# A change to a kernel

A Trainium2 kernel in raw Bass. Each change is traced through the code before it is run; then its result is given, and at the end why.

## The inputs

From the reference program:

~~~python
kernel_name = 'mk_adaln_d2_jaxref_r8_2ec0ef'
~~~

The reference program's inputs, by name, type and shape:

~~~text
L0_attn_x: float32 [8, 256, 512]
L0_attn_A_log: float32 [512, 16]
L0_attn_D: float32 [512]
L0_attn_x_proj_w: float32 [48, 512]
L0_attn_dt_proj_w: float32 [512, 16]
L0_attn_dt_proj_b: float32 [512]
L0_ffn_Wg: float32 [1376, 512]
L0_ffn_Wu: float32 [1376, 512]
L0_ffn_Wd: float32 [512, 1376]
L0_ffn_ag: float32 [1376]
L0_ffn_au: float32 [1376]
L0_ffn_ad: float32 [512]
L0_c: float32 [8, 512]
L0_wmod: float32 [512, 3072]
L1_attn_wq: float32 [512, 512]
L1_attn_wk: float32 [512, 512]
L1_attn_wv: float32 [512, 512]
L1_attn_wo: float32 [512, 512]
L1_ffn_w12: float32 [1024, 512]
L1_ffn_b12: float32 [1024]
L1_ffn_w3: float32 [512, 512]
L1_ffn_b3: float32 [512]
L1_c: float32 [8, 512]
L1_wmod: float32 [512, 3072]
~~~

## The kernel

This version passes the check below. Parts that the changes do not touch are left out, as marked.

~~~python
from contextlib import ExitStack
import numpy as np
from concourse import mybir
F32 = mybir.dt.float32
F32R = mybir.dt.float32r
BF16 = mybir.dt.bfloat16
I32 = mybir.dt.int32
ALU = mybir.AluOpType
ACT = mybir.ActivationFunctionType
AX = mybir.AxisListType
NB, T, D = 8, 256, 512
P = 128
KT = D // P
TT = T // P
NS, DTR = 16, 16
XPR = DTR + 2 * NS
INTER = 1376
MI = (INTER + P - 1) // P
LAST = INTER - (MI - 1) * P
GU = 2 * INTER
W0C = KT * GU + MI * D
EPS = 1e-5
HALF = 2
DR, WR, GR, HR = 2, 3, 2, 3
W0S = 2048
NH = NS // HALF
H, HD = 32, 16
# ... lines 28 to 34 stand in the diff
            ("wmod", 4), ("w0", 4), ("wmod", 5)] + [("w0", j) for j in range(5, W0N)]
SA, CA, GA, SB, CB, GB = range(6)
class Signal:
    def __init__(self, nc, ctx, name, per, ahead=0):
        self.sem = ctx.enter_context(nc.semaphore(name))
        self.per, self.ahead = per, ahead
    def at(self, b, k, back=0):
        return b * self.per + (self.ahead + k - back * self.per)
def wait(eng, signal, b, k):
    eng.wait_ge(signal.sem, signal.at(b, k))
def before(eng, signal, b, k):
    if not (isinstance(b, int) and b == 0):
        eng.wait_ge(signal.sem, signal.at(b, k, back=1))
def program(nc, io, out):
    scratch = lambda n, s: nc.dram_tensor(n, s, F32, kind="Internal").ap()
    scr = {
# ... lines 51 to 55 left out
        "qk": scratch("s_qk", (2, 2, D, T)),
    }
    with ExitStack() as ctx:
        w0 = ctx.enter_context(nc.sbuf_tensor("w0", [P, W0C], F32R))
        flag = ctx.enter_context(nc.sbuf_tensor("flag", [1, 1], I32))
        prologue(nc, io, scr, w0, flag)
        whole_weights(nc, io, scr, w0, flag)
        layer0(nc, io, scr, w0, flag)
    layer1(nc, io, scr, out)
def prologue(nc, io, scr, w0, flag):
    with ExitStack() as ctx:
        sb = lambda n, s, d=F32: ctx.enter_context(nc.sbuf_tensor(n, s, d))
        sem = lambda n: ctx.enter_context(nc.semaphore(n))
        wm = sb("wm", [P, 4, KT, 2 * D])
        raw = sb("raw", [P, 3, W0S])
# ... lines 71 to 82 left out
        pr = ctx.enter_context(nc.psum_tensor("pr", [P, 6, D], F32))
        pc = ctx.enter_context(nc.psum_tensor("pc", [P, 24, NB], F32))
        px = ctx.enter_context(nc.psum_tensor("px", [P, D], F32))
# ... lines 86 to 88 left out
        silu_c, rows_ps, rows_sb, cols_ps, cols_sb, step, stored = (
            sem(n) for n in ("silu_c", "rows_ps", "rows_sb", "cols_ps", "cols_sb", "mod_step", "stored"))
        rounded, compared, counted, sum_ps, flagged = (
            sem(n) for n in ("rounded", "compared", "counted", "sum_ps", "flagged"))
        block = ctx.enter_context(nc.Block())
        w0_cols = lambda j: slice(W0S * j, min(W0S * (j + 1), W0C))
        w0_len = lambda j: min(W0S, W0C - W0S * j)
        @block.sync
        def _(sp):
            sp.dma_start(cT[:], io["cT"]).then_inc(c_in, 16)
            sp.dma_start(ident[:], io["ident"]).then_inc(c_in, 16)
            def wmod(j):
                if j >= 4:
                    sp.wait_ge(rows_ps, j - 3)
                l, g = j // 3, j % 3
                sp.dma_start(wm[:, j % 4], io[f"wmod{l}"][:, :, g * 2 * D:(g + 1) * 2 * D]
                             ).then_inc(wm_in[j % 4], 16)
            def weights(j):
                if j >= 3:
                    sp.wait_ge(compared, j - 2)
                sp.dma_start(raw[:, j % 3, 0:w0_len(j)], io["w0"][:, w0_cols(j)]).then_inc(raw_in[j % 3], 16)
            for what, j in ARRIVALS:
                (wmod if what == "wmod" else weights)(j)
                if (what, j) == ("wmod", 2):
                    sp.dma_start(adr[:], io["ad"].partition_broadcast(NB)).then_inc(v_in, 16)
                    sp.dma_start(b3r[:], io["b3"].partition_broadcast(NB)).then_inc(v_in, 16)
            for l in range(2):
                sp.wait_ge(rows_sb, 6 * (l + 1))
                if l == 0:
                    sp.dma_start(scr["rows"][0], gated[:, 0]).then_inc(stored, 16)
                else:
                    sp.dma_start(scr["rows"][1], rows[:, 1, GA]).then_inc(stored, 16)
                    sp.dma_start(scr["rows"][2], rows[:, 1, GB]).then_inc(stored, 16)
                    sp.dma_start(scr["rows"][3], gated[:, 1]).then_inc(stored, 16)
                sp.wait_ge(cols_sb, l + 1)
                sp.dma_start(scr["cols"][l].rearrange("b p c -> p b c"), cols[:, l]).then_inc(stored, 16)
            sp.wait_ge(stored, 16 * 6)
        @block.scalar
        def _(act):
            act.wait_ge(c_in, 32)
            act.activation(scT[:], cT[:], ACT.Silu).then_inc(silu_c, 1)
            for j in range(W0N):
                act.wait_ge(raw_in[j % 3], 16 * (j // 3 + 1))
                act.copy(w0[:, w0_cols(j)], raw[:, j % 3, 0:w0_len(j)]).then_inc(rounded, 1)
        @block.tensor
        def _(pe):
            pe.wait_ge(c_in, 32)
            pe.wait_ge(silu_c, 1)
            for j in range(6):
                l = j // 3
                pe.wait_ge(wm_in[j % 4], 16 * (j // 4 + 1))
                if j >= 3:
                    pe.wait_ge(rows_sb, 2 * (j - 2))
                for g in range(2):
                    for k in range(KT):
                        ins = pe.matmul(pr[0:NB, 2 * (j % 3) + g, :], scT[:, l, k, :],
                                        wm[:, j % 4, k, g * D:(g + 1) * D], start=(k == 0), stop=(k == KT - 1))
                ins.then_inc(rows_ps, 1)
                if j % 3 == 2:
                    pe.wait_ge(rows_sb, 6 * (l + 1))
                    if l == 1:
                        pe.wait_ge(cols_sb, 1)
                    for m in range(24):
                        ins = pe.transpose(pc[:, m, :], rows[:, l, m // KT, (m % KT) * P:(m % KT + 1) * P],
                                           ident[0:NB, 0:NB])
                    ins.then_inc(cols_ps, 1)
            pe.wait_ge(counted, 3)
            pe.matmul(px[0:1, 0:1], inexact[:, W0N:W0N + 1], ones[:], start=True, stop=True).then_inc(sum_ps, 1)
        @block.vector
        def _(dve):
# ... lines 159 to 191 left out
            def check(j):
                dve.wait_ge(rounded, j + 1)
                src = raw[:, j % 3, 0:w0_len(j)]
# ... lines 195 to 204 left out
def whole_weights(nc, io, scr, w0, flag):
    with ExitStack() as ctx:
        copied = ctx.enter_context(nc.semaphore("w0_copied"))
        block = ctx.enter_context(nc.Block())
        @block.sync
        def _(sp):
            with sp.register("sp_inexact") as reg:
                sp.reg_load(reg, flag[0:1, 0:1])
                n_inexact = sp.snap(reg)
                with sp.If(n_inexact != 0):
                    sp.dma_start(scr["w0"], io["w0"]).then_inc(copied, 16)
                    sp.wait_ge(copied, 16)
                    sp.dma_start(w0[:].bitcast(F32), scr["w0"]).then_inc(copied, 16)
                    sp.wait_ge(copied, 32)
def layer0(nc, io, scr, w0, flag):
    with ExitStack() as ctx:
        sb = lambda n, s, d=F32: ctx.enter_context(nc.sbuf_tensor("l0_" + n, s, d))
        S = lambda n, per, ahead=0: Signal(nc, ctx, "l0_" + n, per, ahead)
# ... lines 223 to 257 left out
        xr = sb("xr", [P, TT, D])
        h2 = xr[:].rearrange("p a (c t) -> p (a c) t", c=2)
        x1 = sb("x1", [P, TT, D])
# ... lines 261 to 268 left out
        tp = ctx.enter_context(nc.psum_tensor("tp", [P, TT, D], F32))
        ys = ctx.enter_context(nc.psum_tensor("ys", [P, KT, T], F32))
        gu = ctx.enter_context(nc.psum_tensor("gu", [P, GR, 2, T], F32))
        op = ctx.enter_context(nc.psum_tensor("op", [P, TT, D], F32))
# ... lines 273 to 307 left out
        block = ctx.enter_context(nc.Block())
        late = MI - 2
        tiles_of = [([], []), ([], []), ([], [0]), ([1], [2]), ([3], [4]), ([5], [6]), ([7], []), ([8], [])]
        inputs = (("stats1", 0), ("norm1", 1), ("features", 2), ("proj", 3), ("z", 3), ("softplus", 4), ("log", 5), ("dt", 6), ("first", 7))
        def body(bo, bs, bf, bp, part):
            for c in range(CH):
                if bs is not None:
                    part("scan", bs, c)
                if c == 0:
                    if bo is not None:
                        part("keep", bo, 0)
                    if bf is not None:
                        part("gate", bf, 0)
                if c == 1 and bf is not None:
                    part("norm2", bf, 0)
                if c < 2 and bo is not None:
                    part("inner", bo, late + c)
                if c == 2 and bo is not None:
                    part("out", bo, 0)
                if bf is not None:
                    for m in tiles_of[c][0]:
                        part("inner", bf, m)
                if bs is not None:
                    part("after", bs, c)
                if c == 1 and bo is not None:
                    part("last", bo, 0)
                if bf is not None:
                    if c == 0:
                        part("x1", bf, 0)
                    if c == 1:
                        part("h2", bf, 0)
                    for m in tiles_of[c][1]:
                        part("inner", bf, m)
                if bp is not None:
                    for name, at in inputs:
                        if at == c:
                            part(name, bp, 0)
        def whole(eng, part):
            for name, at in inputs:
                part(name, 0, 0)
            body(None, 0, None, 1, part)
            body(None, 1, 0, 2, part)
            with eng.Fori(2, NB - 1) as b:
                body(b - 2, b, b - 1, b + 1, part)
            body(NB - 3, NB - 1, NB - 2, None, part)
            body(NB - 2, None, NB - 1, None, part)
            body(NB - 1, None, None, None, part)
        @block.sync
        def _(sp):
            for t, s in ((xpw, "xpw"), (dtw, "dtw"), (vecs, "vecs"), (A, "A_log"), (ident, "ident")):
                sp.dma_start(t[:], io[s]).then_inc(const_in.sem, 16)
            for s in (x2_out, *bc_in):
                sp.sem_inc(s.sem, s.ahead)
            def broadcast_bc(b, h):
                before(sp, w_ready, b, (h + 1) * KT)
                for t, o in ((Bb, 0), (Cb, NS)):
                    sp.dma_start(t[:, h].rearrange("p n t -> p (n t)"),
                                 scr["bc"][o + h * NH:o + (h + 1) * NH, :]
                                 .rearrange("n t -> (n t)").partition_broadcast(P)
                                 ).then_inc(bc_in[h].sem, 16)
            def part(step, b, i):
                if step == "stats1":
                    before(sp, dt_ready, b, 1)
                    sp.dma_start(xa[:], io["x"][b].rearrange("(t p) d -> p t d", p=P)
                                 ).then_inc(xa_in.sem, 16)
                    before(sp, h_ready, b, 1)
                    sp.dma_start(colA[:], scr["cols"][0, b]).then_inc(colA_in.sem, 16)
                elif step == "proj":
                    wait(sp, xp_ready, b, 1)
                    before(sp, bc_in[1], b, 32)
                    sp.dma_start(scr["bc"], xp[DTR:XPR, :]).then_inc(bc_out.sem, 16)
                    wait(sp, bc_out, b, 16)
                    broadcast_bc(b, 0)
                elif step == "scan" and i == 0:
                    broadcast_bc(b, 1)
                elif step == "inner" and i == 1:
                    sp.wait_ge(x2_ready.sem, x2_ready.at(b, 0))
                    sp.dma_start(rowG[:], scr["rows"][0, b].partition_broadcast(P)
                                 ).then_inc(rowG_in.sem, 16)
                elif step == "after" and i == 2:
                    before(sp, h2_ready, b, 1)
                    sp.dma_start(xr[:], io["x"][b].rearrange("(t p) d -> p t d", p=P)
                                 ).then_inc(xr_in.sem, 16)
                    before(sp, h2f_ready, b, 1)
                    sp.dma_start(colB[:], scr["cols"][0, b]).then_inc(colB_in.sem, 16)
                elif step == "out":
                    wait(sp, x2_ready, b, 1)
                    sp.dma_start(scr["x2"][b].rearrange("(t p) d -> p t d", p=P), xo[:]
                                 ).then_inc(x2_out.sem, 16)
            whole(sp, part)
            sp.wait_ge(x2_out.sem, x2_out.at(NB - 1, 16))
        @block.gpsimd
        def _(pool):
# ... lines 401 to 410 left out
            def low(b, m):
                r, s = rows_of(m), m % HR
                wait(pool, hhh_ready, b, m + 1)
                pool.tensor_tensor(hhl[0:r, s], hh[0:r, s], hhh[0:r, s].bitcast(F32),
                                   ALU.subtract).then_inc(hhl_ready.sem, 1)
            def part(step, b, i):
                if step == "stats1":
                    rsqrt(b, 0, mv1, ve1, rs1)
                elif step == "x1":
                    rsqrt(b, 1, mv2, ve2, rs2)
                elif step == "h2":
                    wait(pool, h2f_ready, b, 1)
                    pool.tensor_tensor(h2l[:], h2, h2h[:].bitcast(F32), ALU.subtract).then_inc(h2_ready.sem, 1)
                elif step == "after" and i == 2:
                    before(pool, yT_ps, b, 1)
                    wait(pool, colB_in, b, 16)
                    before(pool, yd_ready, b, 1)
                    pool.tensor_tensor(gD[:], vecs[:, KT:2 * KT], colB[:, GA * KT:(GA + 1) * KT], ALU.mult
                                       ).then_inc(gD_ready.sem, 1)
                    wait(pool, gD_ready, b, 1)
                    pool.tensor_tensor(yt[:], hT[:], gD[:].unsqueeze(2).broadcast_to([P, KT, T]), ALU.mult
                                       ).then_inc(yd_ready.sem, 1)
                elif step == "log":
                    wait(pool, um_ready, b, 1)
                    pool.tensor_tensor(e[:], e[:], u[:], ALU.subtract).then_inc(c_ready.sem, 1)
                    wait(pool, c_ready, b, 1)
                    pool.tensor_tensor(zr[:], zr[:], e[:], ALU.add).then_inc(zc_ready.sem, 1)
                elif step == "inner" and i > 0:
                    low(b, i - 1)
                elif step == "last":
                    low(b, MI - 1)
            whole(pool, part)
        @block.scalar
        def _(act):
# ... lines 445 to 458 left out
            def high(b, m):
# ... lines 460 to 462 left out
                act.copy(hhh[0:r, s], hh[0:r, s]).then_inc(hhh_ready.sem, 1)
            def part(step, b, i):
                if step == "features":
# ... lines 466 to 474 left out
                elif step == "proj":
# ... lines 476 to 478 left out
                    act.copy(xp[:], tp[0:XPR, 0, 0:T]).then_inc(xp_ready.sem, 1)
# ... lines 480 to 492 left out
                elif step == "keep":
                    wait(act, x1_ready, b, 1)
                    act.wait_ge(x2_out.sem, x2_out.at(b, 0))
                    act.copy(xo[:], x1[:]).then_inc(kept.sem, 1)
# ... lines 497 to 501 left out
                elif step == "first":
# ... lines 503 to 515 left out
                elif step == "inner":
# ... lines 517 to 521 left out
                    if i > 0:
                        high(b, i - 1)
                elif step == "last":
                    high(b, MI - 1)
            whole(act, part)
        @block.vector
        def _(dve):
# ... lines 529 to 537 left out
            def stats(b, j, src, bn, mv):
# ... lines 539 to 545 left out
            def normalise(b, j, out, src, mv, rs):
                wait(dve, rs_ready[j], b, 1)
                for t in range(TT):
                    ins = dve.tensor_scalar(out[:, t], src[:, t], mv[:, t, 0:1], rs[:, t:t + 1],
                                            ALU.subtract, ALU.mult)
# ... lines 551 to 561 left out
            def part(step, b, i):
                if step == "stats1":
                    wait(dve, xa_in, b, 16)
                    stats(b, 0, xa, bn1, mv1)
                elif step == "norm1":
# ... lines 567 to 578 left out
                elif step == "first":
# ... lines 580 to 601 left out
                elif step == "x1":
# ... lines 603 to 605 left out
                    dve.tensor_tensor(x1[:], xr[:], tp[:], ALU.add).then_inc(x1_ready.sem, 1)
                    wait(dve, x1_ready, b, 1)
                    stats(b, 1, x1, bn2, mv2)
                elif step == "norm2":
                    normalise(b, 1, xr, x1, mv2, rs2)
# ... lines 611 to 628 left out
        @block.tensor
        def _(pe):
# ... lines 631 to 649 left out
            def gate_up(b, m, exact):
# ... lines 651 to 654 left out
                for g in range(2):
                    for k in range(KT):
                        a = k * GU + g * INTER + m * P
                        for part_, last in ((h2h, False), (h2l, k == KT - 1)):
                            wk = w0[:, a:a + r] if exact else w0f[:, a:a + r]
                            hk = part_[:, k] if exact else part_[:, k].bitcast(F32)
                            ins = pe.matmul(gu[0:r, s, g, :], wk, hk, start=(k == 0 and part_ is h2h), stop=last)
                ins.then_inc(gu_ps.sem, 1)
            def project_down(b, m, exact):
# ... lines 664 to 668 left out
                for t in range(TT):
                    ts = slice(t * P, (t + 1) * P)
# ... lines 671 to 678 left out
            def parts(exact):
                def part(step, b, i):
                    if step == "features":
                        wait(pe, xn_ready[0], b, 1)
                        before(pe, z_ready, b, 1)
                        if not (isinstance(b, int) and b < 2):
                            pe.wait_ge(h2f_ready.sem, h2f_ready.at(b, 1, back=2))
                        to_features(xa).then_inc(lnT_ps[0].sem, 1)
                    elif step == "proj":
# ... lines 688 to 698 left out
                    elif step == "gate":
                        sum_states(b, CH - 1)
                        wait(pe, yt_ready, b, 1)
                        wait(pe, z_ready, b, 1 if isinstance(b, int) and b == NB - 1 else 2)
# ... lines 703 to 706 left out
                    elif step == "norm2":
                        wait(pe, xn_ready[1], b, 1)
                        wait(pe, x1_ready, b, 1)
                        to_features(xr).then_inc(lnT_ps[1].sem, 1)
                    elif step == "inner":
                        if i == 0:
                            gate_up(b, 0, exact)
                        if i + 1 < MI:
                            gate_up(b, i + 1, exact)
                        if i >= 2:
                            project_down(b, i - 2, exact)
                    elif step == "last":
                        project_down(b, MI - 2, exact)
                        project_down(b, MI - 1, exact)
                return part
            with pe.register("n_inexact") as reg:
                pe.reg_load(reg, flag[0:1, 0:1])
                n_inexact = pe.snap(reg)
                with pe.If(n_inexact == 0):
# ... lines 726 to 761 stand in the diff
        identb = sb("identb", [P, P], BF16)
        maskb = sb("maskb", [P, P], BF16)
        cs = sb("cs", [P, 2, 2, T])
        b12 = sb("b12", [P, 2 * KT])
        eps = sb("eps", [P, TT])
        mhalf = sb("mhalf", [P, TT])
        one = sb("one", [P, 1])
        scrap = sb("scrap", [P, 1])
        bn = [sb(f"bn{j}", [P, TT, 6]) for j in (1, 2)]
        mv = [sb(f"mv{j}", [P, TT, 2]) for j in (1, 2)]
        ve = [sb(f"ve{j}", [P, TT]) for j in (1, 2)]
        rs = [sb(f"rs{j}", [P, TT]) for j in (1, 2)]
        xa = sb("xa", [P, TT, D])
# ... lines 775 to 778 left out
        raw = work[:, 0:4 * T].rearrange("p (s f t) -> p s f t", s=2, f=2)
        xsin = work[:, 4 * T:8 * T].rearrange("p (s f t) -> p s f t", s=2, f=2)
        rph, rpl = sb("rph", [P, 2, 2, T], F32R), sb("rpl", [P, 2, 2, T], F32R)
        V = sb("V", [P, TT, HP, 3 * HD])
        Qs, Ks = sb("Qs", [P, HP, T], F32R), sb("Ks", [P, HP, T], F32R)
        Pm = work[:].rearrange("p (s r n) -> p s r n", s=PR, r=2)
        PT = sb("PT", [P, TS, 3 * P])
        nm = sb("nm", [P, TT, H])
        sums, rec = sb("sums", [P, TT, H]), sb("rec", [P, TT, H])
        h2h, h2l = sb("h2h", [P, KT, T], F32R), sb("h2l", [P, KT, T], F32R)
        ath, atl = h2h, h2l
        xr = sb("xr", [P, TT, D])
        colB = sb("colB", [P, 24])
        x1 = sb("x1", [P, TT, D])
        fh = sb("fh", [P, 2, T])
# ... lines 794 to 805 stand in the diff
        qs_in, ks_in = S("qs_in", 16 * 6), S("ks_in", 16 * 6)
        out_done = S("out_done", 16, ahead=16)
        bn_done, var_ready = [S(f"bn_done{j}", TT) for j in (1, 2)], [S(f"var_ready{j}", 1) for j in (1, 2)]
        ve_ready, rs_ready = [S(f"ve_ready{j}", 1) for j in (1, 2)], [S(f"rs_ready{j}", 1) for j in (1, 2)]
        xn_ready, lnT_ps = [S(f"xn_ready{j}", 1) for j in (1, 2)], [S(f"lnT_ps{j}", 1) for j in (1, 2)]
        hf_ready, h_ready = S("hf_ready", 1), S("h_ready", 1)
        qk_ps, raw_ready = S("qk_ps", 2 * KT), S("raw_ready", KT)
        sin_ready, cos_ready = S("sin_ready", KT), S("cos_ready", KT)
        rp_ready, rph_ready, rpl_ready = S("rp_ready", KT), S("rph_ready", KT), S("rpl_ready", KT)
        v_ps, v_ready = S("v_ps", 1), S("v_ready", 1)
        s_ps, max_ready, exp_ready = S("s_ps", HP), S("max_ready", HP), S("exp_ready", HP)
        rec_ready, p_ready = S("rec_ready", HP), S("p_ready", HP)
        pT_ps, pT_ready = S("pT_ps", H), S("pT_ready", H)
# ... lines 819 to 825 left out
        block = ctx.enter_context(nc.Block())
        by_side = lambda c: HD ** -0.5 if c < KT // 2 else 1.0
        def body(b, n, part):
            if b is not None:
                for g in range(HP + PR + 1):
                    part("attend", b, g)
                    if g == 0 and n is not None:
                        part("fetch", n, 0)
                    if g == 0 and not (isinstance(b, int) and b == 0):
                        part("down", b - 1, 0)
                    if g == 2:
                        if not (isinstance(b, int) and b == 0):
                            part("out", b - 1, 0)
                        part("load", b, 0)
                    if n is not None and g == 6:
                        part("stats", n, 0)
# ... lines 842 to 852 stand in the diff
            for i in range(2 * KT):
                if n is not None:
                    part("qk", n, i)
                if i == 0 and b is not None:
                    part("xnorm", b, 0)
                if i == 5 and b is not None:
                    part("norm2", b, 0)
                if i == 3 and b is not None:
                    part("h2", b, 0)
                    part("h2_low", b, 0)
            if n is not None:
                part("v", n, 0)
# ... lines 865 to 872 stand in the diff
            body(NB - 1, None, part)
            part("down", NB - 1, 0)
            part("out", NB - 1, 0)
        @block.sync
        def _(sp):
# ... lines 878 to 883 stand in the diff
                stack, arrived = ((Qs, qs_in), (Ks, ks_in))[w]
                before(sp, pv_done, b, H)
                for j in range(3):
                    p0 = 64 * par + HD * j
                    part_ = (j == 2, j == 1)[w]
                    sp.dma_start(stack[p0:p0 + HD].bitcast(F32).rearrange("d g t -> d (g t)"),
                                 scr["qk"][w, int(part_)].rearrange("(d r g) t -> r d (g t)", r=2, d=HD)[par]
                                 ).then_inc(arrived.sem, 16)
            def part(step, b, i):
                if step == "fetch":
                    before(sp, lnT_ps[0], b, 1)
# ... lines 895 to 902 stand in the diff
                    sp.dma_start(rowF[:, 1], scr["rows"][3, b].partition_broadcast(P)).then_inc(rowF1_in.sem, 16)
                elif step == "norm2":
                    wait(sp, oa_ready, b, 1)
                    sp.dma_start(rowF[:, 0], scr["rows"][2, b].partition_broadcast(P)).then_inc(rowF0_in.sem, 16)
                elif step == "qk" and i % 2 == 1:
                    c, s = i // 2, i // 2 % 2
                    w, m = c // 2, c % 2
                    wait(sp, rph_ready, b, c + 1)
                    wait(sp, rpl_ready, b, c + 1)
                    for j, t in enumerate((rph, rpl)):
                        sp.dma_start(scr["qk"][w, j].rearrange("(f m p) t -> m p f t", f=2, p=P)[m],
                                     t[:, s].bitcast(F32)).then_inc(rp_out[s].sem, 16)
                    if c == 2:
                        stacked(b, 0, 0)
                    elif c == 3:
                        stacked(b, 0, 1)
                        stacked(b, 1, 0)
                        stacked(b, 1, 1)
                elif step == "out":
                    wait(sp, xo_ready, b, 1)
                    sp.dma_start(out[b].rearrange("(t p) d -> p t d", p=P), x1[:]).then_inc(out_done.sem, 16)
            loop(sp, part)
            sp.wait_ge(out_done.sem, out_done.at(NB - 1, 16))
        @block.gpsimd
        def _(pool):
# ... lines 928 to 937 left out
            def low(out_, full, high, ready, need, b, k):
                wait(pool, need, b, k)
                pool.tensor_tensor(out_, full, high.bitcast(F32), ALU.subtract).then_inc(ready.sem, 1)
            def part(step, b, i):
                if step == "stats":
                    rsqrt(b, 0)
                elif step == "features":
                    low(hl[:], hf[:], hh[:], h_ready, hf_ready, b, 1)
                elif step == "qk" and i % 2 == 1:
                    c, s = i // 2, i // 2 % 2
                    wait(pool, sin_ready, b, c + 1)
                    pool.tensor_tensor(raw[:, s], raw[:, s], cs[:, c % 2, 0].unsqueeze(1).broadcast_to([P, 2, T]),
                                       ALU.mult).then_inc(cos_ready.sem, 1)
                elif step == "attend" and 1 <= i <= HP:
                    g = i - 1
                    wait(pool, rec_ready, b, g + 1)
                    for q in range(TT):
                        p = Pm[:, g % PR, :, q * P:(1 + 2 * q) * P]
                        ins = pool.tensor_tensor(p, p, rec[:, q, 2 * g:2 * g + 2].unsqueeze(2)
                                                 .broadcast_to([P, 2, (1 + q) * P]), ALU.mult)
                    ins.then_inc(p_ready.sem, 1)
                elif step == "proj":
                    rsqrt(b, 1)
                elif step == "inner" and i == 1:
                    low(fhl[:, 1], fh[:, 1], fhh[:, 1], fhl_ready, fhh_ready, b, 2)
                    wait(pool, rowF1_in, b, 16)
                    wait(pool, xn_ready[1], b, 1)
                    pool.tensor_tensor(x1[:], x1[:], rowF[:, 1].unsqueeze(1).broadcast_to([P, TT, D]),
                                       ALU.add).then_inc(x1b_ready.sem, 1)
                elif step == "inner":
                    low(fhl[:, i % 2], fh[:, i % 2], fhh[:, i % 2], fhl_ready, fhh_ready, b, i + 1)
            loop(pool, part)
        @block.scalar
        def _(act):
            act.wait_ge(const_in.sem, 64)
            act.copy(identb[:], ident[:]).then_inc(set_up.sem, 1)
            act.copy(maskb[:], work[:, 0:P]).then_inc(set_up.sem, 1)
            act.wait_ge(set_up.sem, 6)
            def modulated(src, full, high, col, s, c, ready):
                for k in range(KT):
                    for out_ in (full, high):
                        ins = act.activation(out_[:, k], src[:, k], ACT.Identity,
                                             bias=col[:, s * KT + k:s * KT + k + 1],
                                             scale=col[:, c * KT + k:c * KT + k + 1])
                ins.then_inc(ready.sem, 1)
            def rotated_high(b, c):
                s = c % 2
                if c >= 2:
                    wait(act, rp_out[s], b, 32)
                else:
                    before(act, rp_out[s], b, 64)
                wait(act, rp_ready, b, c + 1)
                act.activation(rph[:, s], raw[:, s], ACT.Copy, scale=by_side(c)).then_inc(rph_ready.sem, 1)
            def inner_high(b, i):
                if i >= 2:
                    wait(act, fdown, b, i - 1)
# ... lines 994 to 1000 stand in the diff
                elif step == "qk" and i % 2 == 1:
                    c, s = i // 2, i // 2 % 2
                    if c >= 2:
                        wait(act, rpl_ready, b, c - 1)
                    elif c == 0:
                        before(act, pT_ps, b, H)
                    wait(act, qk_ps, b, i + 1)
                    act.copy(raw[:, s], bank[:, (i - 1) % 4:(i - 1) % 4 + 2, 0:T]).then_inc(raw_ready.sem, 1)
                    if c > 0:
                        rotated_high(b, c - 1)
                    if c == KT - 1:
                        rotated_high(b, c)
                elif step == "v":
                    wait(act, v_ps, b, 1)
                    before(act, pv_done, b, H)
                    for r in range(2):
                        ins = act.copy(V[:, :, :, 2 * HD * r:2 * HD * r + HD],
# ... lines 1018 to 1033 left out
                elif step == "split":
                    wait(act, pv_done, b, H)
                    act.copy(ath[:], attT).then_inc(ath_ready.sem, 1)
# ... lines 1037 to 1051 left out
        @block.vector
        def _(dve):
            dve.wait_ge(const_in.sem, 64)
            dve.wait_ge(set_up.sem, 6)
            def stats(b, j, src):
# ... lines 1057 to 1059 left out
                dve.tensor_copy(scrap[:], mhalf[:, 0:1])
                for t in range(TT):
                    ins = dve.bn_aggr(mv[j][:, t], bn[j][:, t])
                ins.then_inc(var_ready[j].sem, 1)
            def normalise(b, j, out_, src):
                wait(dve, rs_ready[j], b, 1)
                for t in range(TT):
                    ins = dve.tensor_scalar(out_[:, t], src[:, t], mv[j][:, t, 0:1], rs[j][:, t:t + 1],
                                            ALU.subtract, ALU.mult)
                ins.then_inc(xn_ready[j].sem, 1)
            def rotated_low(b, c):
                s = c % 2
                wait(dve, rph_ready, b, c + 1)
# ... lines 1073 to 1079 stand in the diff
                    normalise(b, 0, xa, xa)
                elif step == "qk" and i % 2 == 1:
                    c, s = i // 2, i // 2 % 2
                    wait(dve, raw_ready, b, c + 1)
                    dve.tensor_tensor(xsin[:, s], raw[:, s], cs[:, c % 2, 1].unsqueeze(1).broadcast_to([P, 2, T]),
                                      ALU.mult).then_inc(sin_ready.sem, 1)
                    if c > 0:
                        rotated_low(b, c - 1)
                    wait(dve, cos_ready, b, c + 1)
                    dve.tensor_tensor(raw[:, s, 0], raw[:, s, 0], xsin[:, s, 1], ALU.subtract)
                    dve.tensor_tensor(raw[:, s, 1], raw[:, s, 1], xsin[:, s, 0], ALU.add).then_inc(rp_ready.sem, 1)
                    if c == KT - 1:
                        rotated_low(b, c)
                elif step == "attend":
# ... lines 1094 to 1105 left out
                    if PR <= i < HP + PR:
                        for r in range(2):
# ... lines 1108 to 1111 left out
                            dve.tensor_copy(PT[:, h % TS], tp[:, r, 0:3 * P]).then_inc(pT_ready.sem, 1)
                elif step == "split":
                    wait(dve, ath_ready, b, 1)
                    dve.tensor_tensor(atl[:], attT, ath[:].bitcast(F32), ALU.subtract).then_inc(atl_ready.sem, 1)
                elif step == "proj":
# ... lines 1117 to 1119 left out
                    dve.tensor_tensor(x1[:], tp[:], rowA.unsqueeze(1).broadcast_to([P, TT, D]),
# ... lines 1121 to 1123 left out
                    dve.tensor_tensor(x1[:], x1[:], xr[:], ALU.add).then_inc(x1_ready.sem, 1)
                    wait(dve, x1_ready, b, 1)
                    stats(b, 1, x1)
                elif step == "xnorm":
                    normalise(b, 1, xr, x1)
                elif step == "h2_low":
                    wait(dve, h2f_ready, b, 1)
                    dve.tensor_tensor(h2l[:], hf[:], h2h[:].bitcast(F32), ALU.subtract).then_inc(h2_ready.sem, 1)
# ... lines 1132 to 1136 left out
                elif step == "out":
# ... lines 1138 to 1140 left out
                    dve.tensor_tensor(xr[:], pv[:], rowF[:, 0].unsqueeze(1).broadcast_to([P, TT, D]),
# ... lines 1142 to 1144 left out
                    dve.tensor_tensor(x1[:], x1[:], xr[:], ALU.add).then_inc(xo_ready.sem, 1)
            loop(dve, part)
        @block.tensor
        def _(pe):
            pe.wait_ge(set_up.sem, 6)
            pe.sem_inc(pv_done.sem, pv_done.ahead)
            def split3(out_, a_h, a_l, b_h, b_l, first, last):
                pe.matmul(out_, a_h, b_h, start=first, stop=False)
# ... lines 1153 to 1159 left out
            def project(out_, th, tl, j):
                for t in range(TT):
                    ts = slice(t * P, (t + 1) * P)
                    for k in range(KT):
                        a = wcol(j, k)
                        ins = split3(out_[:, t, :], th[:, k, ts], tl[:, k, ts], wh[:, a:a + D], wl[:, a:a + D],
                                     k == 0, k == KT - 1)
                return ins
            def scores(b, g):
# ... lines 1169 to 1173 left out
                for r in range(2):
                    o, ps = bank[:, 2 * (g % 2) + r, :], slice(64 * r, 64 * r + 3 * HD)
# ... lines 1176 to 1192 left out
            def values(b, g):
# ... lines 1194 to 1197 left out
                for r in range(2):
                    v = V[:, :, g, HD * r:HD * r + 2 * HD]
                    h = 2 * g + r
                    wait(pe, pT_ready, b, h + 1)
                    pe.matmul(o, v[:, 0, :], PT[:, h % TS, 0:T], start=(r == 0), stop=False, skip_group_check=True)
                    ins = pe.matmul(o[:, P:T], v[:, 1, :], PT[:, h % TS, T:3 * P], start=False, stop=(r == 1),
                                    skip_group_check=True)
                    ins.then_inc(pv_done.sem, 1)
            def inner_down(b, i):
                wait(pe, fhl_ready, b, i + 1)
                if i == 0 and not (isinstance(b, int) and b == NB - 1):
                    wait(pe, v_ready, b + 1, 1)
                for t in range(TT):
                    ts, a = slice(t * P, (t + 1) * P), wcol(4, i)
                    ins = split3(pv[:, t, :], fhh[:, i % 2, ts], fhl[:, i % 2, ts], wh[:, a:a + D], wl[:, a:a + D],
# ... lines 1213 to 1218 stand in the diff
                            before(pe, fh_ready, b, 2 * i + 2)
                            if isinstance(b, int) and b == 0:
                                wait(pe, raw_ready, b, KT)
                        if i == 0:
                            before(pe, h2f_ready, b, 1)
                        scores(b, i)
                    if PR <= i < HP + PR:
                        transposed(b, i - PR)
                    if i > PR:
                        values(b, i - PR - 1)
                elif step == "features":
                    wait(pe, xn_ready[0], b, 1)
                    before(pe, exp_ready, b, HP)
                    to_features(hT_ps, xa).then_inc(lnT_ps[0].sem, 1)
                elif step == "proj":
# ... lines 1234 to 1236 left out
                elif step == "qk":
# ... lines 1238 to 1242 left out
                    for k in range(KT):
                        a = wcol(w, k) + m * P
                        ins = split3(bank[:, s, 0:T], wh[:, a:a + P], wl[:, a:a + P], hh[:, k], hl[:, k],
                                     k == 0, k == KT - 1)
                    ins.then_inc(qk_ps.sem, 1)
                elif step == "norm2":
                    wait(pe, xn_ready[1], b, 1)
                    to_features(tpT, xr).then_inc(lnT_ps[1].sem, 1)
# ... lines 1251 to 1253 left out
                elif step == "inner":
                    if i == 0:
                        wait(pe, h2_ready, b, 1)
                    if not (isinstance(b, int) and b == NB - 1):
                        wait(pe, raw_ready, b + 1, (KT + i) // 2 + 1)
                    for g in range(2):
                        for k in range(KT):
                            a = w12col(k) + g * D + i * P
                            ins = split3(bank[:, i, g * T:(g + 1) * T], wh[:, a:a + P], wl[:, a:a + P],
# ... lines 1263 to 1271 left out
def kernel(**inputs):
# ... lines 1273 to 1289 left out
    arrays = {
# ... lines 1291 to 1303 left out
        "w1": f(np.concatenate([tiles(w).reshape(P, -1) for w in
# ... lines 1305 to 1311 left out
    io = {n: nc.dram_tensor("in_" + n, a.shape, F32, kind="ExternalInput").ap() for n, a in arrays.items()}
    out = nc.dram_tensor("out", (NB, T, D), F32, kind="ExternalOutput").ap()
    program(nc, io, out)
    r = run(nc, [{"in_" + n: a for n, a in arrays.items()}], core_ids=[0])
    return r.results[0]["out"]
~~~

## The check

Each version is built for the chip and then run in the instruction-level simulator with its race detector on. The run must end, and the outputs must be finite and agree with the reference within bounds. A version can fail by a data race, a semaphore race, a deadlock, NaN or inf, wrong values, a read of memory that it has not written, or a refusal by the build. The simulator fills memory that was never written with NaN and refuses most reads of bytes that still belong to an earlier tile.

## Change 1, to the kernel above

~~~diff
--- before.py
+++ after.py
@@ -28,7 +28,8 @@
 HP = H // 2
 PR, TS = 3, 4
 W1C = 5 * KT * D + KT * 2 * D
-W1S = 2048
+W1S = 1024
+W1N = W1C // W1S
 CH = HALF * KT
 W0N = (W0C + W0S - 1) // W0S
 ARRIVALS = [("wmod", 0), ("wmod", 1), ("wmod", 2), ("w0", 0), ("w0", 1), ("w0", 2), ("wmod", 3), ("w0", 3),
@@ -726,36 +727,11 @@
                     whole(pe, parts(True))
                 with pe.Else():
                     whole(pe, parts(False))
-def layer1_weights(nc, io, wh, wl):
-    with ExitStack() as ctx:
-        N = (W1C + W1S - 1) // W1S
-        raw = ctx.enter_context(nc.sbuf_tensor("w1raw", [P, 3, W1S], F32))
-        arrived = [ctx.enter_context(nc.semaphore(f"w1_arrived{j}")) for j in range(3)]
-        high, low = (ctx.enter_context(nc.semaphore(n)) for n in ("w1_high", "w1_low"))
-        block = ctx.enter_context(nc.Block())
-        @block.sync
-        def _(sp):
-            for j in range(N):
-                if j >= 3:
-                    sp.wait_ge(low, j - 2)
-                sp.dma_start(raw[:, j % 3], io["w1"][:, j * W1S:(j + 1) * W1S]).then_inc(arrived[j % 3], 16)
-        @block.scalar
-        def _(act):
-            for j in range(N):
-                act.wait_ge(arrived[j % 3], 16 * (j // 3 + 1))
-                act.copy(wh[:, j * W1S:(j + 1) * W1S], raw[:, j % 3]).then_inc(high, 1)
-        @block.vector
-        def _(dve):
-            for j in range(N):
-                dve.wait_ge(high, j + 1)
-                a = slice(j * W1S, (j + 1) * W1S)
-                dve.tensor_tensor(wl[:, a], raw[:, j % 3], wh[:, a].bitcast(F32), ALU.subtract).then_inc(low, 1)
 def layer1(nc, io, scr, out):
     with ExitStack() as ctx:
         sb = lambda n, s, d=F32: ctx.enter_context(nc.sbuf_tensor("l1_" + n, s, d))
         S = lambda n, per, ahead=0: Signal(nc, ctx, "l1_" + n, per, ahead)
         wh, wl = sb("wh", [P, W1C], F32R), sb("wl", [P, W1C], F32R)
-        layer1_weights(nc, io, wh, wl)
         wcol = lambda j, k: j * KT * D + k * D
         w12col = lambda k: 5 * KT * D + k * 2 * D
         ident = sb("ident", [P, P])
@@ -794,12 +770,16 @@
         fhh, fhl = sb("fhh", [P, 2, T], F32R), sb("fhl", [P, 2, T], F32R)
         rowF = sb("rowF", [P, 2, D])
         rowA = rowF[:, 0]
+        chunk = [t.rearrange("p a b -> p (a b)")[:, 0:W1S] for t in (PT[:], xr[:], x1[:], rowF[:])]
+        WS = len(chunk)
         bank = ctx.enter_context(nc.psum_tensor("l1_bank", [P, 4, D], F32))
         tp = ctx.enter_context(nc.psum_tensor("l1_tp", [P, TT, D], F32))
         pv = ctx.enter_context(nc.psum_tensor("l1_pv", [P, TT, D], F32))
         feat = lambda t: t.rearrange("p a (c t) -> p (a c) t", c=2)
         hT_ps, tpT, attT = feat(bank[:, 2:4]), feat(tp[:]), feat(pv[:])
         const_in, set_up = S("const_in", 0), S("set_up", 0)
+        w1_in = [S(f"w1_in{j}", 0) for j in range(WS)]
+        w1_high, w1_low = S("w1_high", 0), S("w1_low", 0)
         xa_in, colA_in, xr_in, colB_in = S("xa_in", 16), S("colA_in", 16), S("xr_in", 16), S("colB_in", 16)
         rowA_in, rowF0_in, rowF1_in = S("rowA_in", 16), S("rowF0_in", 16), S("rowF1_in", 16)
         rp_out = [S(f"rp_out{j}", 16 * KT) for j in range(2)]
@@ -842,11 +822,7 @@
                     if n is not None and g == 8:
                         part("norm1", n, 0)
                 part("split", b, 0)
-            elif n is not None:
-                part("fetch", n, 0)
-                part("stats", n, 0)
-                part("norm1", n, 0)
-            if n is not None:
+            if b is not None and n is not None:
                 part("features", n, 0)
             if b is not None:
                 part("proj", b, 0)
@@ -865,8 +841,18 @@
             if b is not None:
                 for m in range(KT):
                     part("inner", b, m)
+        def first(part):
+            for step in ("fetch", 0, 1, "stats", 2, 3, "norm1", 4, "features", 5, ("qk", 0), 6, ("qk", 1), 7,
+                         ("qk", 2), 8, 9, ("qk", 3), 10, 11, ("qk", 4), 12, ("qk", 5), 13, ("qk", 6), ("qk", 7),
+                         "v"):
+                if isinstance(step, int):
+                    part("weights", 0, step)
+                elif isinstance(step, tuple):
+                    part(step[0], 0, step[1])
+                else:
+                    part(step, 0, 0)
         def loop(eng, part):
-            body(None, 0, part)
+            first(part)
             body(0, 1, part)
             with eng.Fori(1, NB - 1) as b:
                 body(b, b + 1, part)
@@ -878,6 +864,10 @@
             for t, s in ((ident[:], "ident"), (work[:, 0:P], "mask"), (cs[:], "cs"), (b12[:], "b12")):
                 sp.dma_start(t, io[s]).then_inc(const_in.sem, 16)
             sp.sem_inc(out_done.sem, out_done.ahead)
+            def weights(j):
+                if j >= WS:
+                    sp.wait_ge(w1_low.sem, j + 1 - WS)
+                sp.dma_start(chunk[j % WS], io["w1"][:, j * W1S:(j + 1) * W1S]).then_inc(w1_in[j % WS].sem, 16)
             def stacked(b, w, par):
                 for s in range(2):
                     wait(sp, rp_out[s], b, 32 * (w + 1))
@@ -895,8 +885,15 @@
                     sp.dma_start(xa[:], scr["x2"][b].rearrange("(t p) d -> p t d", p=P)).then_inc(xa_in.sem, 16)
                     before(sp, hf_ready, b, 1)
                     sp.dma_start(colA[:], scr["cols"][1, b]).then_inc(colA_in.sem, 16)
+                elif step == "weights":
+                    for j in range(WS - 1) if i == 0 else ():
+                        weights(j)
+                    if i + WS - 1 < W1N:
+                        weights(i + WS - 1)
                 elif step == "load":
                     before(sp, xo_ready, b, 1)
+                    if isinstance(b, int) and b == 0:
+                        sp.wait_ge(w1_low.sem, W1N)
                     sp.dma_start(xr[:], scr["x2"][b].rearrange("(t p) d -> p t d", p=P)).then_inc(xr_in.sem, 16)
                     sp.dma_start(colB[:], scr["cols"][1, b]).then_inc(colB_in.sem, 16)
                     sp.dma_start(rowA, scr["rows"][1, b].partition_broadcast(P)).then_inc(rowA_in.sem, 16)
@@ -994,7 +991,10 @@
                 wait(act, fh_ready, b, i + 1)
                 act.copy(fhh[:, i % 2], fh[:, i % 2]).then_inc(fhh_ready.sem, 1)
             def part(step, b, i):
-                if step == "features":
+                if step == "weights":
+                    act.wait_ge(w1_in[i % WS].sem, 16 * (i // WS + 1))
+                    act.copy(wh[:, i * W1S:(i + 1) * W1S], chunk[i % WS]).then_inc(w1_high.sem, 1)
+                elif step == "features":
                     wait(act, colA_in, b, 16)
                     wait(act, lnT_ps[0], b, 1)
                     modulated(hT_ps, hf, hh, colA, SA, CA, hf_ready)
@@ -1073,7 +1073,12 @@
                 dve.scalar_tensor_tensor(rpl[:, s], raw[:, s], by_side(c), rph[:, s].bitcast(F32),
                                          ALU.mult, ALU.subtract).then_inc(rpl_ready.sem, 1)
             def part(step, b, i):
-                if step == "stats":
+                if step == "weights":
+                    dve.wait_ge(w1_high.sem, i + 1)
+                    a = slice(i * W1S, (i + 1) * W1S)
+                    dve.tensor_tensor(wl[:, a], chunk[i % WS], wh[:, a].bitcast(F32), ALU.subtract
+                                      ).then_inc(w1_low.sem, 1)
+                elif step == "stats":
                     wait(dve, xa_in, b, 16)
                     stats(b, 0, xa)
                 elif step == "norm1":
@@ -1213,6 +1218,13 @@
                                  i == 0, i == KT - 1)
                 ins.then_inc(fdown.sem, 1)
             def part(step, b, i):
+                if isinstance(b, int) and b == 0:
+                    if step == "qk" and i % KT == 0:
+                        pe.wait_ge(w1_low.sem, (i // KT + 1) * KT * D // W1S)
+                    elif step == "v":
+                        pe.wait_ge(w1_low.sem, 3 * KT * D // W1S)
+                    elif step == "proj":
+                        pe.wait_ge(w1_low.sem, W1N)
                 if step == "attend":
                     if i < HP:
                         if i < 2:
~~~

### Trace

1. The hunks in order.
   - W1S becomes 1024, and W1N = W1C // W1S is new.
   - `layer1_weights` is removed: its block, its `w1raw` buffer, five semaphores, and its call.
   - `chunk` takes the first 1024 columns of PT, xr, x1 and rowF. WS, `w1_in[0..3]`, `w1_high` and `w1_low` are new.
   - `body` loses its b=None prologue. `first` replaces it and interleaves "weights" steps.
   - SP gains `weights(j)`, the "weights" step, and a wait in "load" at b=0.
   - ACT and DVE gain "weights" steps.
   - PE gains waits on `w1_low` at b=0.

2. Shapes. W1C = 5·4·512 + 4·2·512 = 14336, so W1N = 14 exactly, with no tail lost. PT is [P,4,384], or 1536 columns, so 0:1024 fits. xr, x1 and rowF are each [P,2,512] = 1024. All four are F32 SBUF with adjacent dims, so the merge is contiguous and dim 0 stays the partition. WS = 4. `first` lists 0,1 | 2,3 | 4 | 5 | 6 | 7 | 8,9 | 10,11 | 12 | 13: each index once, ascending. The raw buffer (3·2048·4 = 24 KiB) disappears and no buffer is added, so space does not grow.

3. Slot reuse. SP at i=0 issues j=0,1,2 and then j=3, with no wait. At i=1 it issues j=4 after `w1_low >= 1`; at i=5, j=8 after `>= 5`; at i=10, j=13 after `>= 10`. From i=11 on, i+3 = 14 is not below 14 and nothing is issued. Could j=4 overwrite PT while ACT still reads chunk 0? DVE's low for chunk 0 waited `w1_high >= 1`, which is ACT's completed copy, so `w1_low >= 1` covers both readers. For j=13 (slot 1), chunk 9's low is increment 10, which matches.

4. Arrival counts. ACT waits `w1_in[i % 4] >= 16*(i//4+1)`: i=0 is slot 0 at 16, i=6 is slot 2 at 32, i=13 is slot 1 at 64. Slot 1 carries j=1,5,9,13, four DMAs, total 64. The Trainium skill warns that two DMAs in flight on one semaphore can fill each other's count. Here j+4 is issued only after low of j, which follows full arrival of j. No two share a semaphore in flight.

5. Does SP block on a qk wait while ACT needs chunks not yet issued? At ("qk",1), SP waits `rph_ready` 1, which ACT produces only in ("qk",3), after its weights 7, 8 and 9. SP has by then run steps 0..6, so j up to 9 is issued. ACT and DVE can therefore reach qk 3. That one is exactly sufficient.

6. The next such points. Before SP's ("qk",3), steps 7, 8 and 9 issue j=10, 11, 12. The wait there is for rph/rpl 2, made at ACT/DVE ("qk",5), which follow weights 10, 11, 12: enough. SP steps 10 and 11 issue j=13 and nothing. At ("qk",5) SP waits for rph/rpl 3, made in ("qk",7), after weights 13: issued. At ("qk",7) it needs count 4, also made in qk 7 by the `c == KT - 1` branch.

7. SP's own `w1_low` waits. Step 4 needs low >= 4: DVE does 0..3 before norm1. Step 5 needs 5 and step 6 needs 6: DVE runs 4 and 5 after norm1, and ACT's 5 after "features". Features needs `lnT_ps`, from PE after `xn_ready`, from DVE norm1, which needs the xa fetch issued first by SP and the Pool rsqrt. None of these depends on a later SP step. Step 9 (j=12) needs low >= 9: DVE's weight 8 lies after DVE qk 1, whose raw and cos inputs come from PE (with chunks 0,1 only), ACT and Pool. No cycle appears.

8. PE waits against weight columns. `wcol(j,k)` gives 2048 columns per matrix. qk i=0 waits `1*4*512//1024` = 2, covering columns 0..2047. i=4 waits 4, covering 2048..4095. SP's own `w = c // 2` agrees with matrix i//4; PE's line computing w is left out. "v" waits 6, covering matrix 2, and "proj" waits 14. w1_low k implies high k through DVE's wait, so wh and wl are both present. `low` is attached to the producing DVE instruction, hence completion.

9. Can any PE matmul use later columns before 14? In body(0,1) the order is attend b=0 (no weight), features n=1, proj b=0 (waits 14), then qk n=1, "v", inner. "down" of 0 comes later still. The calls with b=1 or a loop variable skip the waits but follow proj on the in-order PE queue. Closed.

10. Owners of the borrowed buffers. xr and rowF: "load" at b=0 waits `w1_low >= 14` before DMA into xr, then colB, rowA, and the rowF[:, 1] DMA that follows directly in the same branch. x1 is first written by DVE in "proj", behind DVE's wait on `o_ps`, which PE raises after its own wait for `w1_low >= 14`, so after every weights read by DVE and, via w1_high, after every ACT read. PT is written by DVE in attend at i >= PR, behind `pT_ps`, which PE raises after Pool's `p_ready`, itself behind DVE's `rec_ready`, so after every weights read too, and `PT[:, h % TS]` gets all 384 columns. PE reads PT only behind pT_ready. No stale weight value is consumed.

11. Do fetch, stats, norm1, features, qk or v of layer 1 touch those four before the chunks finish? Stats and norm1 use xa; features use hT_ps, hf, hh; qk uses bank, raw (in work), xsin, cs, rph, rpl; v writes V. work holds mask and raw, but it is not a chunk. The Pool setup lines are left out; nothing printed has them touch a chunk.

12. Removed block. Its end ordered wh/wl before layer 1's main block; steps 8 and 9 supply that order by semaphore. The removed b=None body ran fetch, stats, norm1, features, qk 0..7, v; `first` runs the same in the same order. `body(0, 1)` and the later calls have b set, so the new `b is not None and n is not None` loses nothing. Pool and PE have no "weights" branch and fall through harmlessly.

13. Operand legality. The ACT copy F32 to F32R and the DVE subtract with bitcast keep the old forms on SBUF, at half width. DMA F32 to F32 on SP has no cast. The DVE subtract has two SBUF inputs both starting at partition 0. Semaphores grow by a few, far below 256 (the core's count, of which some are reserved) in the printed list.

14. Weighing. No fault was found. The riskiest new access is the DMA into xr/rowF in "load", closed by `sp.wait_ge(w1_low.sem, W1N)`. The riskiest ordering is SP blocking in ("qk",1), closed by j=9 having been issued at step 6. The forecast is a pass.

Verdict before the run: it passes the check (chance of passing: 91 in 100).

### Result

The version passed the check.

## Why change 1 passed

A near version deadlocked:

~~~text
DeadlockException: Deadlock detected!
simulate(): machine quiescent with 30 timeline(s) still parked — deadlock:
  core 0 I-5309: parked on SemWait { wait: SyncWait { sync_type: semaphore, id: 221, ant_name: Some("l1_rph_ready"), wait_mode: sem_ge_imm, wait_value: Some(2), wait_reg: None }, receive_overhead_ns: 0 }
  core 0 I-5545: parked on SemWait { wait: SyncWait { sync_type: semaphore, id: 218, ant_name: Some("l1_sin_ready"), wait_mode: sem_ge_imm, wait_value: Some(3), wait_reg: None }, receive_overhead_ns: 35 }
[cut]
~~~

From that version to this one:

~~~diff
--- before.py
+++ after.py
@@ -844,5 +844,5 @@
         def first(part):
             for step in ("fetch", 0, 1, "stats", 2, 3, "norm1", 4, "features", 5, ("qk", 0), 6, ("qk", 1), 7,
-                         ("qk", 2), 8, 9, ("qk", 3), 10, 11, ("qk", 4), 12, 13, ("qk", 5), ("qk", 6), ("qk", 7),
+                         ("qk", 2), 8, 9, ("qk", 3), 10, 11, ("qk", 4), 12, ("qk", 5), 13, ("qk", 6), ("qk", 7),
                          "v"):
                 if isinstance(step, int):
~~~

The riskiest spot is the relative order of chunk steps and rotary steps in `first`. SP issues chunk j, from j = 3 on, at step j-3, so chunk 13 leaves at step 10, and step 10 stands after SP's `("qk", 3)`. There SP runs `wait(sp, rph_ready, b, c + 1)` with c = 1, value 2. ACT raises that count in `("qk", 5)` through `rotated_high(b, c - 1)`. In this version only chunks up to 12 precede `("qk", 5)` on ACT and DVE, and step 9, before `("qk", 3)`, has issued chunk 12.

The near version put 13 before `("qk", 5)`. ACT would then wait for `w1_in[1]` at 64, which needs chunk 13, while SP held chunk 13 behind rph 2. The message shows `l1_rph_ready` parked at 2, likely SP, and `l1_sin_ready` parked at 3, likely Pool in its `("qk", 5)`, because DVE never got past chunk 13. The printed part does not name the `w1_in` wait.

The rule comes from the code: each engine runs `first` in order, so a chunk needed before an event may not be issued behind a wait for that event. The simulator pass settles nothing about the chip.

The trace in hindsight. Step 6 decided it: the wait in `("qk",3)` for count 2, made at `("qk",5)` after chunks up to 12, recounts correctly. Step 14 calls the block in `("qk",1)` the riskiest ordering; `("qk",3)` has the same zero margin, 12 needed and 12 issued, and is where the near version stopped. Step 13's "far below 256" holds for the printed list, which declares 50 semaphores in layer 1, but some declarations are left out; the message prints id 221, and an id is not a count. The pass settles that the build accepts it. Step 11 leaned on left-out Pool setup lines, and step 8 on a left-out line for w; the run exposed no fault in either.

To carry over. When a staged load is interleaved into an in-order step list, take each wait the loading engine meets, find the step that satisfies it on the other engines, and check that every chunk consumed before that step was issued before the wait.
